# A change to a kernel

A Trainium2 kernel in raw Bass. Each change is traced through the code before it is run; then its result is given, and at the end why.

## The inputs

From the reference program:

~~~python
kernel_name = 'mk_vit_tower_cls_d4_tok_img256_r4_1f2343'
~~~

The reference program's inputs, by name, type and shape:

~~~text
x: float32 [2, 64, 128, 64]
cls_tok: float32 [1, 1, 64]
L0_tok_W: float32 [64, 1152]
L0_attn_Wqkv: float32 [64, 192]
L0_attn_Wproj: float32 [64, 64]
L0_attn_bproj: float32 [64]
L0_attn_ln_g: float32 [64]
L0_attn_ln_b: float32 [64]
L0_attn_Wg1: float32 [64, 16]
L0_attn_bg1: float32 [16]
L0_attn_Wg2: float32 [16, 64]
L0_attn_bg2: float32 [64]
L0_ffn_gate_w: float32 [64, 8]
L0_ffn_gate_b: float32 [8]
L0_ffn_w1: float32 [8, 64, 256]
L0_ffn_b1: float32 [8, 256]
L0_ffn_w2: float32 [8, 256, 64]
L0_ffn_b2: float32 [8, 64]
L1_attn_gamma: float32 [64]
L1_attn_beta: float32 [64]
L1_attn_Wq: float32 [64, 256]
L1_attn_Wk: float32 [64, 256]
L1_attn_Wv: float32 [64, 256]
L1_attn_Wg: float32 [64, 256]
L1_attn_bg: float32 [256]
L1_attn_Wo: float32 [256, 64]
L1_attn_bo: float32 [64]
L1_ffn_Wg: float32 [64, 8]
L1_ffn_bg: float32 [8]
L1_ffn_W1: float32 [8, 64, 128]
L1_ffn_b1: float32 [8, 128]
L1_ffn_W2: float32 [8, 128, 64]
L1_ffn_b2: float32 [8, 64]
L2_attn_dt: float32 [64, 16]
L2_attn_B_w: float32 [16, 64]
L2_attn_C_w: float32 [64, 16]
L2_attn_conv_w: float32 [64, 1, 4]
L2_attn_conv_b: float32 [64]
L2_attn_in_w: float32 [128, 64]
L2_attn_in_b: float32 [128]
L2_attn_out_w: float32 [64, 64]
L2_attn_out_b: float32 [64]
L2_attn_gamma: float32 [64]
L2_attn_beta: float32 [64]
L2_ffn_router_w1: float32 [64, 32]
L2_ffn_router_b1: float32 [32]
L2_ffn_router_w2: float32 [32, 6]
L2_ffn_router_b2: float32 [6]
L2_ffn_expert_w1: float32 [6, 64, 64]
L2_ffn_expert_b1: float32 [6, 64]
L2_ffn_expert_w2: float32 [6, 64, 64]
L2_ffn_expert_b2: float32 [6, 64]
L2_ffn_expert_w3: float32 [6, 64, 64]
L2_ffn_expert_b3: float32 [6, 64]
L3_attn_position_states: float32 [1, 2048, 64]
L3_attn_W_in: float32 [256, 64]
L3_attn_conv_w: float32 [128, 4]
L3_attn_conv_b: float32 [128]
L3_attn_W_x: float32 [48, 128]
L3_attn_W_dt: float32 [128, 16]
L3_attn_b_dt: float32 [128]
L3_attn_A_log: float32 [128, 16]
L3_attn_Dp: float32 [128]
L3_attn_W_out: float32 [64, 128]
L3_attn_W_lin: float32 [64, 64]
L3_attn_b_lin: float32 [64]
L3_attn_ln1_g: float32 [64]
L3_attn_ln1_b: float32 [64]
L3_attn_W_exp: float32 [128, 64]
L3_attn_b_exp: float32 [128]
L3_attn_W_sq: float32 [64, 128]
L3_attn_b_sq: float32 [64]
L3_attn_ln2_g: float32 [64]
L3_attn_ln2_b: float32 [64]
L3_ffn_Wg: float32 [64, 8]
L3_ffn_bg: float32 [8]
L3_ffn_bias: float32 [8]
L3_ffn_W1: float32 [8, 64, 128]
L3_ffn_b1: float32 [8, 128]
L3_ffn_W2: float32 [8, 128, 64]
L3_ffn_b2: float32 [8, 64]
~~~

## The kernel

This version passes the check below. Parts that the changes do not touch are left out, as marked.

~~~python
import concourse.bass as bass
from concourse import mybir
from contextlib import ExitStack
F32 = mybir.dt.float32
BF16 = mybir.dt.bfloat16
F32R = mybir.dt.float32r
ALU = mybir.AluOpType
ACT = mybir.ActivationFunctionType
AX = mybir.AxisListType
NB = 2
D = 64
P = NB * D
NTOK = 1025
NCH, CH = 3, 342
TP = NCH * CH
NT, TT = 9, 114
NV, NN = 64, 16
CAPACITY = 321
EPS = 1e-5
LAST = NTOK - (NCH - 1) * CH
# ... lines 21 to 27 stand in the diff
    [("a1_g", 1), ("a1_b", 1), ("a1_wq", 256), ("a1_wk", 256), ("a1_wv", 256), ("a1_wg", 512), ("a1_bg", 2),
     ("a1_wo", 128), ("a1_bo", 1), ("tdiff", 128), ("f1_gate", 16), ("f1_gbias", 16), ("f1_b2", 128)],
# ... lines 30 to 48 left out
class Steps:
    def __init__(self, sem):
        self.sem = sem
        self.n = 0
    def mark(self, instruction):
        self.n += 1
        instruction.then_inc(self.sem, 1)
        return self.n
    def settle(self, engine, instruction):
        engine.wait_ge(self.sem, self.mark(instruction))
class Chip:
    def __init__(self, nc, ctx):
        self.nc, self.ctx = nc, ctx
        def sb(name, shape, dt=F32):
            return ctx.enter_context(nc.sbuf_tensor(name, shape, dt))
# ... lines 64 to 77 stand in the diff
    def sem(self, name):
        return self.nc.alloc_semaphore(name)
# ... lines 80 to 92 left out
    def w(self, name, rows=128, first=0, cols=None, row0=0):
        at, n = COL[name]
        return self.small[row0:row0 + rows, at + first:at + first + (n - first if cols is None else cols)]
    def need(self, engine, group):
        engine.wait_ge(self.small_loaded[group], 16)
def chunk(t, c):
    return t[:, c * CH:(c + 1) * CH]
def chunks(t):
    return t.rearrange("p (c n) -> p c n", n=CH)
def norm_tensor(chip, k, src, ready=None):
    nc, pe = chip.nc, chip.nc.tensor
# ... lines 104 to 125 stand in the diff
        act_func_set_id=table_set, name=nc.get_next_instruction_name(), engine=mybir.EngineType.Activation))
def norm_scalar(chip, k, twice=False):
    nc, a = chip.nc, chip.nc.scalar
    eps = chip.w("eps", first=1 if twice else 0, cols=1)
# ... lines 130 to 136 stand in the diff
                             scale=1.0 + EPS if twice else 1.0).then_inc(chip.ln_log, 1)
        a.wait_ge(chip.ln_log, NCH * k + c + 1)
        nc.scalar.activation(chunk(chip.rs, c), chunk(chip.sq, c), ACT.Exp,
                             scale=-0.5).then_inc(chip.ln_rstd, 1)
def tokenise(chip, x, xedge, tokw, cls2, small):
    nc = chip.nc
    with ExitStack() as ctx:
        def sb(name, shape):
            return ctx.enter_context(nc.sbuf_tensor(name, shape, F32))
# ... lines 146 to 180 left out
        def _(pe):
            pe.wait_ge(s_w, 16)
            chip.need(pe, 0)
            dft = chip.w("dft", rows=18)
            for d in range(D):
                for half in range(2):
                    last = nc.tensor.matmul(pw[64 * half:64 * half + 64, 8 * d:8 * d + 8], tw[:, d, :],
                                            dft[:, 8 * half:8 * half + 8], start=True, stop=True)
            last.then_inc(s_wp, 1)
            pe.wait_ge(s_wl, 1)
            pe.wait_ge(s_e, 16)
            for r in range(4):
                last = nc.tensor.matmul(pe_edge, wl[:, r].rearrange("p t d -> p (t d)"),
                                        xe[:, :, :].rearrange("p b v -> p (b v)"), start=(r == 0), stop=(r == 3))
            last.then_inc(s_edge, 1)
            for b in range(NB):
                for j in range(2):
                    pe.wait_ge(s_x[b][j], 16)
                    for r in range(4):
                        last = nc.tensor.matmul(chip.psum[:, 2 * b + j, :], wl[:, r].rearrange("p t d -> p (t d)"),
                                                xt[:, b, 8 * j:8 * j + 8, r, :], start=(r == 0), stop=(r == 3))
                    last.then_inc(s_conv, 1)
        @block.vector
        def _(v):
            nc.vector.memset(chip.h[:, NTOK:TP], 0.0).then_inc(s_hi, 1)
            v.wait_ge(s_wp, 1)
            nc.vector.tensor_copy(wl[:, :, :, :], pw.rearrange("p (d t r) -> p r t d", t=2, r=4)).then_inc(s_wl, 1)
            for b in range(NB):
                hv = chip.h[64 * b:64 * b + 64, 1:NTOK].rearrange("p (v n) -> p n v", n=NN)
                v.wait_ge(s_lo, 2 * b + 2)
                for n0, n1, src in ((0, 7, chip.psum[64:128, 2 * b, NV:8 * NV]),
                                    (7, 15, chip.psum[64:128, 2 * b + 1, :])):
                    nc.vector.tensor_tensor(hv[:, n0:n1, :], src.rearrange("p (m v) -> p m v", v=NV),
                                            hv[:, n0:n1, :], ALU.add).then_inc(s_hi, 1)
# ... lines 215 to 218 left out
def linear_attention(chip):
    nc = chip.nc
    k_ln = chip.next_norm()
    with ExitStack() as ctx:
        def sb(name, shape):
            return ctx.enter_context(nc.sbuf_tensor(name, shape, F32))
        xn, ke, q, g = sb("xn", [P, TP]), sb("ke", [P, TP]), sb("q", [P, TP]), sb("g", [P, TP])
# ... lines 226 to 232 stand in the diff
             "rstd2", "k", "xn", "gate1", "gate1_act", "gate2", "v", "v_sb", "neg_max", "kexp", "q", "q_sb",
             "kt", "kt_sb", "context", "context_sb", "out", "gated", "proj"))
        s_step = chip.stage_sem("a0_dve_step")
# ... lines 236 to 238 left out
        pa, pb, pc = chip.pa, chip.pb, chip.pc
        @block.tensor
        def _(pe):
            norm_tensor(chip, k_ln, chip.h)
            chip.need(pe, 1)
            for c in range(NCH):
                pe.wait_ge(chip.ln_out, NCH * k_ln + c + 1)
                nc.tensor.matmul(pa[:, c, 0:CH], chip.w("a0_wk"), chunk(chip.xl, c), start=True, stop=True).then_inc(s_k, 1)
            pe.wait_ge(s_r2, NCH)
            for j in range(NT):
                last = nc.tensor.matmul(pb[0:TT, j // 3, 128 * (j % 3):128 * (j % 3) + 128],
                                        chip.xl[:, TT * j:TT * j + TT], chip.w("a0_wv"), start=True, stop=True)
            last.then_inc(s_v, 1)
# ... lines 252 to 262 left out
            for j in range(NT):
                last = nc.tensor.transpose(pb[0:TT, j // 3, 128 * (j % 3):128 * (j % 3) + 128],
                                           ke[:, TT * j:TT * j + TT], chip.w("ident"))
            last.then_inc(s_kt, 1)
# ... lines 267 to 274 left out
            for j in range(NT):
                last = nc.tensor.matmul(pc[:, 0, 0:128], kt[:, j, :], vt[:, j, :], start=(j == 0), stop=(j == NT - 1))
            last.then_inc(s_cx, 1)
# ... lines 278 to 285 left out
        def _(act):
            norm_scalar(chip, k_ln)
            for c in range(NCH):
# ... lines 289 to 291 left out
                nc.scalar.activation(chunk(rs2, c), chunk(sq2, c), ACT.Exp, scale=-0.5).then_inc(s_r2, 1)
            act.wait_ge(s_nmax, 1)
            for c in range(NCH):
                n = LAST if c == NCH - 1 else CH
                nc.scalar.activation(ke[:, c * CH:c * CH + n], pa[:, c, 0:n], ACT.Exp, bias=nmax[:, :],
                                     accum_out=ksum[:, c:c + 1]).then_inc(s_ke, 1)
            for c in range(NCH):
                act.wait_ge(s_g1, c + 1)
                nc.scalar.activation(hg[:, c * CH:(c + 1) * CH], pc[0:32, c % 2, 0:CH], ACT.Gelu,
                                     bias=chip.w("a0_bg1", rows=32)).then_inc(s_hg, 1)
# ... lines 302 to 304 left out
            for c in range(NCH):
                act.wait_ge(s_g2, c + 1)
                nc.scalar.activation(chunk(g, c), pc[:, c % 2, 0:CH], ACT.Sigmoid,
                                     bias=chip.w("a0_bg2")).then_inc(s_gate, 1)
# ... lines 309 to 316 stand in the diff
                last = steps.mark(nc.vector.reduce_max(kmax[:, c:c + 1], pa[:, c, 0:n], AX.X))
            v.wait_ge(s_step, last)
# ... lines 319 to 325 stand in the diff
            v.wait_ge(s_v, 1)
            nc.vector.tensor_copy(vt[:, :, :].rearrange("p (c j) n -> p c j n", c=3), pb[0:TT, :, 0:384].rearrange("p c (j n) -> p c j n", n=128)
# ... lines 328 to 335 left out
            nc.vector.scalar_tensor_tensor(cx[:, :], pc[:, 0, 0:128], kinv[:, 1:2], chip.w("a0_mask"),
# ... lines 337 to 341 left out
            for c in range(NCH):
                v.wait_ge(s_p, c + 1)
                nc.vector.scalar_tensor_tensor(chunk(chip.h, c), pb[:, c, 0:CH], chip.w("a0_bproj"),
                                               chunk(chip.h, c), ALU.add, ALU.add).then_inc(s_step, 1)
def route_vector(chip, steps, r, kind, n_e, group_bias2, s):
# ... lines 347 to 370 left out
    def spread():
        nc.vector.tensor_tensor(r["d"][:, :, :], lg[:, :, :], over_experts(m1), ALU.subtract).then_inc(s["d"], 1)
# ... lines 373 to 432 left out
HS_RING = 3
LEAD = 2
BARRED_WORD = (40 + 127) << 7
def experts2(chip, name, slab, group, n_e, hc, func, kind):
    nc = chip.nc
    k_ln = chip.next_norm()
# ... lines 439 to 446 left out
    with ExitStack() as ctx:
        def sb(nm, shape, dt=F32):
            return ctx.enter_context(nc.sbuf_tensor(nm, shape, dt))
# ... lines 450 to 468 left out
        pa, pb, pc = chip.pa, chip.pb, chip.pc
# ... lines 470 to 486 left out
        def _(pe):
# ... lines 488 to 510 left out
            def first(i, n):
# ... lines 512 to 516 left out
                for b in range(NB):
                    out = hidden[m % 2][:, b, 0:CH]
                    for part in range(2):
                        last = nc.tensor.matmul(out, wsp[:, k, part, 128 * h:128 * h + 128], chunk(xsp[:, b], c),
                                                start=(part == 0), stop=(part == 1 and weighted))
                    if not weighted:
                        last = nc.tensor.matmul(out, sel(i, k, b), chunk(r["rows16"][0:sel_rows], c), start=False, stop=True)
                last.then_inc(s["first"], 1)
                if weighted:
                    pe.wait_ge(s["spread_sb"], 2 * nu * i + m + 1)
                    nc.tensor.matmul(gate_bank[m % 2][:, 0:CH], sel(i, k, 0), chunk(r["rows16"][0:sel_rows], c),
                                     start=True, stop=True).then_inc(s["spread"], 1)
            def second(i, n):
# ... lines 530 to 536 left out
                for b in range(NB):
                    last = nc.tensor.matmul(out[64 * b:64 * b + 64, 0:CH], second_w[:, k, 64 * h:64 * h + 64], hs[:, n % HS_RING, b, :],
                                            start=weighted, stop=weighted, skip_group_check=True)
                last.then_inc(s["second"], 1)
# ... lines 541 to 555 left out
        def _(act):
            norm_scalar(chip, k_ln)
            act.wait_ge(chip.ln_out, NCH * (k_ln + 1))
            for b in range(NB):
                half = slice(64 * b, 64 * b + 64)
                nc.scalar.activation(xsp[half, b], chip.xl[half, :], ACT.Copy).then_inc(s["high"], 1)
# ... lines 562 to 567 left out
            with act.Fori(0, pairs) as i:
                for n in range(2 * nu):
                    k, c, h = unit(n)
                    if weighted:
                        act.wait_ge(s["spread"], 2 * nu * i + n + 1)
# ... lines 573 to 579 left out
                    nc.scalar.activation(hs[:, n % HS_RING], hidden[n % 2][:, :, 0:CH], func,
                                         bias=col(k, h)).then_inc(s["act"], 1)
            if kind == "switch":
                for c in range(NCH):
                    act.wait_ge(s["prob"], c + 1)
                    nc.scalar.activation(chunk(probs, c), pb[:, c, 0:CH], ACT.Copy).then_inc(s["prob_sb"], 1)
# ... lines 586 to 592 stand in the diff
            for b in range(NB):
                own, other = slice(64 * b, 64 * b + 64), slice(64 - 64 * b, 128 - 64 * b)
                nc.vector.tensor_tensor(xsp[other, b], chip.xl[own, :], xsp[own, b].bitcast(F32),
                                        ALU.subtract).then_inc(s["low"], 1)
            v.wait_ge(s["rows"], 1)
            if kind == "switch":
# ... lines 599 to 603 left out
                steps.settle(v, nc.vector.tensor_scalar(thr[:, :], pc[0:e2, 0, 0:1], -1.0, float(CAPACITY), ALU.mult, ALU.add))
# ... lines 605 to 607 left out
                nc.vector.tensor_scalar(r["rows16"][0:e2, :], cnt[:, :], 1.0, None, ALU.subtract).then_inc(s["rows_sb"], 1)
            else:
# ... lines 610 to 613 left out
                else:
                    nc.vector.tensor_copy(chunks(r["rows"][0:k_rows]), pb[0:k_rows, :, 0:CH]).then_inc(s["rows_sb"], 1)
                    nc.vector.tensor_scalar(chunks(r["rows16"][0:k_rows]), pb[0:k_rows, :, 0:CH], 1.0, None,
                                            ALU.subtract).then_inc(s["rows_sb"], 1)
# ... lines 618 to 622 left out
            def split_weights(i, k):
# ... lines 624 to 626 left out
                nc.vector.tensor_tensor(wsp[:, k, 1], of_expert(i, k, 0, hid), wsp[:, k, 0].bitcast(F32),
                                        ALU.subtract).then_inc(s["wsplit"], 1)
# ... lines 629 to 672 left out
def row_attention(chip):
    nc = chip.nc
    k_ln = chip.next_norm()
# ... lines 676 to 678 left out
    with ExitStack() as ctx:
        def sb(name, shape):
            return ctx.enter_context(nc.sbuf_tensor(name, shape, F32))
# ... lines 682 to 684 left out
        prod = sb("a1prod", [P, NB, hc])
# ... lines 686 to 689 left out
        s_mn, s_t, s_ts, s_g, s_gs, s_a, s_red, s_d, s_att, s_wa, s_gp, s_gate, s_o, s_og, s_y, s_h, s_step = (
# ... lines 691 to 693 left out
        pa, pb, pc = chip.pa, chip.pb, chip.pc
        units = [(s, k, c) for s in range(NB) for k in range(2) for c in range(NCH)]
        @block.tensor
        def _(pe):
            norm_tensor(chip, k_ln, chip.h)
            chip.need(pe, 2)
            for j in range(NT):
                pe.wait_ge(s_mn, 4)
                last = nc.tensor.transpose(pa[0:TT, j // 3, 128 * (j % 3):128 * (j % 3) + 128],
                                           mn[:, TT * j:TT * j + TT], chip.w("ident"))
            last.then_inc(s_t, 1)
# ... lines 705 to 713 left out
            for j in range(NT):
                last = nc.tensor.matmul(pc[:, 0, 0:128], mt[:, j, :], mt[:, j, :], start=(j == 0), stop=(j == NT - 1))
            last.then_inc(s_g, 1)
# ... lines 717 to 736 left out
            for s in range(NB):
                for c in range(NCH):
                    for k in range(2):
                        pe.wait_ge(s_og, 6 * s + 3 * k + c + 1)
                        last = nc.tensor.matmul(pa[64 * s:64 * s + 64, c, 0:CH], chip.w("a1_wo", first=64 * k, cols=64),
                                                g[:, s, k, c * CH:(c + 1) * CH], start=(k == 0), stop=(k == 1))
                    last.then_inc(s_y, 1)
        @block.scalar
        def _(act):
            norm_scalar(chip, k_ln, twice=True)
            chip.need(act, 2)
            for u, (s, k, c) in enumerate(units):
                if u == 3:
                    act.wait_ge(s_g, 1)
                    nc.scalar.activation(gram[:, :], pc[:, 0, 0:128], ACT.Copy).then_inc(s_gs, 1)
                if u == 9:
                    act.wait_ge(s_d, 1)
                    nc.scalar.activation(att[:, :, :], pc[:, 1, 0:NB * n_heads].rearrange("p (s h) -> p s h", s=NB),
                                         ACT.Sigmoid, scale=scale).then_inc(s_att, 1)
                act.wait_ge(s_gp, u + 1)
                nc.scalar.activation(g[:, s, k, c * CH:(c + 1) * CH], pb[:, u % 3, 0:CH], ACT.Sigmoid,
                                     bias=chip.w("a1_bg", first=k, cols=1)).then_inc(s_gate, 1)
# ... lines 759 to 765 stand in the diff
                nc.vector.tensor_scalar(chunk(mn, c), chunk(chip.xl, c), chip.w("a1_g"), chip.w("a1_b"),
                                        ALU.mult, ALU.add).then_inc(s_mn, 1)
            v.wait_ge(s_mn, 3)
            nc.vector.memset(mn[:, NTOK:TP], 0.0).then_inc(s_mn, 1)
# ... lines 770 to 772 left out
            for s in range(NB):
                v.wait_ge(s_a, s + 1)
                steps.settle(v, nc.vector.tensor_tensor(prod[:, s, :], pa[:, s, 0:hc], chip.w("a1_wk"), ALU.mult))
            nc.vector.tensor_reduce(red[:, :, :], prod[:, :, :].rearrange("p s (h c) -> p s h c", c=c_head), AX.X,
                                    ALU.add).then_inc(s_red, 1)
            v.wait_ge(s_att, 1)
            for s in range(NB):
                last = nc.vector.tensor_tensor(wa[:, s, :].rearrange("p (h c) -> p h c", c=c_head),
                                               chip.w("a1_wv").rearrange("p (h c) -> p h c", c=c_head),
                                               att[:, s, :].unsqueeze(2).to_broadcast([P, n_heads, c_head]), ALU.mult)
            last.then_inc(s_wa, 1)
            for u, (s, k, c) in enumerate(units):
# ... lines 785 to 787 left out
                nc.vector.tensor_tensor(gs, pc[:, u % 2, 0:CH], gs, ALU.mult).then_inc(s_og, 1)
# ... lines 789 to 792 left out
def scan_attention(chip):
    nc = chip.nc
    k_ln = chip.next_norm()
    ns = 32
    with ExitStack() as ctx:
        def sb(name, shape):
            return ctx.enter_context(nc.sbuf_tensor(name, shape, F32))
# ... lines 800 to 804 left out
        acc, col = sb("a2acc", [P, 2 * NCH]), sb("a2col", [P, 6])
        s_xp, s_xps, s_res, s_ress, s_conv, s_da, s_das, s_db, s_y, s_y2, s_y2s, s_p, s_o, s_m, s_negm, s_sq, s_v, s_vl, s_rs, s_h, s_step = (
# ... lines 807 to 810 left out
        pa, pb, pc = chip.pa, chip.pb, chip.pc
        @block.tensor
        def _(pe):
            norm_tensor(chip, k_ln, chip.h)
            chip.need(pe, 3)
            for c in range(NCH):
                pe.wait_ge(chip.ln_out, NCH * k_ln + c + 1)
                nc.tensor.matmul(pa[:, c, 0:CH], chip.w("a2_wxp"), chunk(chip.xl, c), start=True, stop=True).then_inc(s_xp, 1)
            for c in range(NCH):
                nc.tensor.matmul(pb[:, c, 0:CH], chip.w("a2_wres"), chunk(chip.xl, c), start=True, stop=True).then_inc(s_res, 1)
# ... lines 821 to 836 left out
            nc.tensor.matmul(pc[:, 0, 0:NCH], chip.w("chmean"), acc[:, 0:NCH], start=True, stop=True).then_inc(s_m, 1)
            pe.wait_ge(s_sq, 1)
            nc.tensor.matmul(pc[:, 1, 0:1], chip.w("chmean"), col[:, 1:2], start=True, stop=True).then_inc(s_v, 1)
        @block.scalar
        def _(act):
            norm_scalar(chip, k_ln)
            for c in range(NCH):
                act.wait_ge(s_xp, c + 1)
                nc.scalar.activation(xp[:, 3 + c * CH:3 + (c + 1) * CH], pa[:, c, 0:CH], ACT.Identity,
                                     bias=chip.w("a2_bxp")).then_inc(s_xps, 1)
            for c in range(NCH):
                act.wait_ge(s_da, c + 1)
                nc.scalar.activation(da[:, c * CH:(c + 1) * CH], pa[0:ns, c, 0:CH], ACT.Exp).then_inc(s_das, 1)
            for c in range(NCH):
# ... lines 851 to 857 stand in the diff
            act.wait_ge(s_vl, 1)
            nc.scalar.activation(col[:, 3:4], col[:, 2:3], ACT.Exp, scale=-0.5).then_inc(s_rs, 1)
        @block.vector
        def _(v):
# ... lines 862 to 868 stand in the diff
                a = c * CH
# ... lines 870 to 898 left out
            nc.vector.tensor_reduce(col[:, 0:1], pc[:, 0, 0:NCH], AX.X, ALU.add, negate=True).then_inc(s_negm, 1)
# ... lines 900 to 903 left out
            nc.vector.tensor_tensor(chip.h[:, 0:NTOK], chip.h[:, 0:NTOK], o[:, 0:NTOK], ALU.add).then_inc(s_h, 1)
def experts3(chip, slab):
    nc = chip.nc
    k_ln = chip.next_norm()
# ... lines 908 to 910 left out
    with ExitStack() as ctx:
        def sb(nm, shape, dt=F32):
            return ctx.enter_context(nc.sbuf_tensor(nm, shape, dt))
# ... lines 914 to 922 left out
        pa, pb, pc = chip.pa, chip.pb, chip.pc
# ... lines 924 to 933 left out
        def _(pe):
            norm_tensor(chip, k_ln, chip.h)
            chip.need(pe, 3)
            for c in range(NCH):
                pe.wait_ge(chip.ln_out, NCH * k_ln + c + 1)
                nc.tensor.matmul(pa[0:64, c, 0:CH], chip.w("f2_rw1"), chunk(chip.xl, c), start=True, stop=True).then_inc(s["router"], 1)
            pe.wait_ge(s["router_sb"], NCH)
            for j in range(NT):
                last = nc.tensor.matmul(pc[0:TT, 1, e2 * j:e2 * j + e2], rh[:, TT * j:TT * j + TT],
                                        chip.w("f2_gate", rows=64), start=True, stop=True)
            last.then_inc(s["logits"], 1)
            pe.wait_ge(s["gates"], 1)
            for j in range(NT):
                last = nc.tensor.transpose(pb[0:k_rows, j // 3, TT * (j % 3):TT * (j % 3) + TT], r["tg"][:, j, :],
                                           chip.w("ident", rows=TT, cols=TT))
            last.then_inc(s["rows"], 1)
# ... lines 950 to 970 left out
            def pair(i, last_pair):
                for n in range(2 * nu):
# ... lines 973 to 978 left out
                    nc.tensor.matmul(pa[:, c, 0:CH], ws[:, k, 256:384], hg[:, n % ring, :], start=False, stop=False,
                                     skip_group_check=True).then_inc(s["third"], 1)
# ... lines 981 to 988 left out
        def _(act):
            norm_scalar(chip, k_ln)
            for c in range(NCH):
                act.wait_ge(s["router"], c + 1)
                nc.scalar.activation(rh[:, c * CH:(c + 1) * CH], pa[0:64, c, 0:CH], ACT.Relu,
                                     bias=chip.w("f2_rb1", rows=64)).then_inc(s["router_sb"], 1)
            route_scalar(chip, r, "probs", s)
            act.sem_inc(s["act"], ring)
            with act.Fori(0, pairs) as i:
                for n in range(2 * nu):
# ... lines 999 to 1001 left out
                    nc.scalar.activation(h1[:, n % ring, :], pc[:, n % ring, 0:CH], ACT.Relu,
                                         bias=ws[:, k, 384:385]).then_inc(s["act"], 1)
# ... lines 1004 to 1010 stand in the diff
            nc.vector.tensor_copy(chunks(r["rows"][:, :]), pb[0:k_rows, :, 0:CH]).then_inc(s["rows_sb"], 1)
# ... lines 1012 to 1026 left out
def mamba(chip, selbc):
    nc = chip.nc
    k_ln, k_ln1, k_ln2 = chip.next_norm(), chip.next_norm(), chip.next_norm()
    n_s = 16
    with ExitStack() as ctx:
        def sb(name, shape, dt=F32):
            return ctx.enter_context(nc.sbuf_tensor(name, shape, dt))
        sel = sb("a3sel", [128, n_s * 2 * 128], BF16)
        xs = sb("a3xs", [128, NB, 3 + TP])
        xc, z, dt, u = (sb("a3" + n, [128, NB, TP]) for n in ("xc", "z", "dt", "u"))
# ... lines 1037 to 1040 left out
        bcp = sb("a3bcp", [128, NB, TP], BF16)
        an, ddp = sb("a3an", [128, n_s]), sb("a3ddp", [128, 128])
        da, hst, cs, pr = (sb("a3" + n, [128, 2, TP]) for n in ("da", "hst", "cs", "pr"))
        dbx = sb("a3dbx", [128, 2, TP])
        m1 = sb("a3m1", [P, TP])
        r1, n1 = sb("a3r1", [P, TP]), sb("a3n1", [P, TP])
        names = ("sel_loaded", "xs", "xs_sb", "z", "z_sb", "conv", "xc", "dbl", "dbl_sb", "dt", "abs", "exp", "log",
                 "dt_pos", "dt_done", "parts", "aexp", "a", "dp", "u", "b_spread", "c_spread", "da", "dbx", "scan",
                 "c_sb", "prod", "summed", "start", "yo", "wout", "wout_sb", "wlin", "r1", "n1", "up", "up_sb",
                 "down", "r2", "n2", "h", "step")
        s = {x: chip.stage_sem("a3_" + x) for x in names}
        block = ctx.enter_context(nc.Block())
# ... lines 1053 to 1058 stand in the diff
        @block.tensor
        def _(pe):
            norm_tensor(chip, k_ln, chip.h)
            chip.need(pe, 4)
            pe.wait_ge(chip.ln_out, NCH * (k_ln + 1))
            for b, c in bc:
                nc.tensor.matmul(bank[b][:, c, 0:CH], chip.w("a3_win", first=128 * b, cols=128), chunk(chip.xl, c),
                                 start=True, stop=True).then_inc(s["xs"], 1)
            for n, (b, c) in enumerate(bc):
                pe.wait_ge(s["xs_sb"], n + 1)
                nc.tensor.matmul(bank[b][:, c, 0:CH], chip.w("a3_win", first=256 + 128 * b, cols=128),
                                 chunk(chip.xl, c), start=True, stop=True).then_inc(s["z"], 1)
            for n, (b, c) in enumerate(bc):
                pe.wait_ge(s["z_sb"], n + 1)
                pe.wait_ge(s["xc"], b + 1)
                nc.tensor.matmul(bank[b][0:48, c, 0:CH], chip.w("a3_wx"), chunk(xc[:, b], c), start=True,
                                 stop=True).then_inc(s["dbl"], 1)
            for n, (b, c) in enumerate(bc):
# ... lines 1077 to 1079 left out
            pe.wait_ge(s["sel_loaded"], 16)
            pe.wait_ge(s["parts"], 2)
# ... lines 1082 to 1107 stand in the diff
                    nc.tensor.matmul(pa[:, c, 0:CH], ddp[:, :], chunk(xc[:, b], c), start=True, stop=False,
# ... lines 1109 to 1118 stand in the diff
                                 start=True, stop=True).then_inc(s["wout"], 1)
            for c in range(NCH):
# ... lines 1121 to 1132 stand in the diff
        @block.scalar
        def _(act):
            norm_scalar(chip, k_ln)
            chip.need(act, 4)
            nc.scalar.activation(an[:, :], chip.w("a3_alog"), ACT.Exp).then_inc(s["aexp"], 1)
            for n, (b, c) in enumerate(bc):
# ... lines 1139 to 1141 left out
            for n, (b, c) in enumerate(bc):
                act.wait_ge(s["z"], n + 1)
                nc.scalar.activation(chunk(z[:, b], c), bank[b][:, c, 0:CH], ACT.Silu).then_inc(s["z_sb"], 1)
            for b in range(NB):
                act.wait_ge(s["conv"], b + 1)
                nc.scalar.activation(xc[:, b], xc[:, b], ACT.Silu).then_inc(s["xc"], 1)
            for n, (b, c) in enumerate(bc):
                act.wait_ge(s["dbl"], n + 1)
                nc.scalar.activation(chunk(dbl[:, b], c), bank[b][0:48, c, 0:CH], ACT.Copy).then_inc(s["dbl_sb"], 1)
            for b in range(NB):
                act.wait_ge(s["dt"], NCH * (b + 1))
                nc.scalar.activation(chunks(t1[:, b]), bank[b][:, :, 0:CH], ACT.Abs, bias=chip.w("a3_bdt")).then_inc(s["abs"], 1)
# ... lines 1154 to 1157 left out
            for b in range(NB):
                act.wait_ge(s["exp"], b + 1)
                nc.scalar.activation(da[:, b], t1[:, b], ACT.Ln, bias=chip.w("eps", first=2, cols=1)).then_inc(s["log"], 1)
            act.wait_ge(s["a"], 1)
            act.wait_ge(s["dt_done"], NB)
            act.sem_inc(s["c_sb"], 2)
            for b in range(NB):
                with act.Fori(0, n_s // 2) as i:
                    for k in range(2):
                        g = n_s * b + k
                        act.wait_ge(s["scan"], 2 * i + g + 1)
                        nc.scalar.activation(da[:, k], dt[:, b], ACT.Exp, scale=an[:, bass.ds(2 * i + k, 1)]
                                             ).then_inc(s["da"], 1)
                        act.wait_ge(s["prod"], 2 * i + g + 1)
                        for c in range(NCH):
                            act.wait_ge(s["c_spread"], 6 * i + 3 * g + c + 1)
                            nc.scalar.activation(chunk(cs[:, k], c), pc[:, (3 * k + c) % 2, 0:CH], ACT.Copy
                                                 ).then_inc(s["c_sb"], 1)
            for c in range(NCH):
# ... lines 1177 to 1183 stand in the diff
            norm_scalar(chip, k_ln2)
        @block.gpsimd
        def _(pool):
            pool.sem_inc(s["prod"], 2)
            for b in range(NB):
                with pool.Fori(0, n_s // 2) as i:
                    for k in range(2):
                        g = n_s * b + k
                        pool.wait_ge(s["scan"], 2 * i + g + 1 + 2)
                        pool.wait_ge(s["c_sb"], 6 * i + 3 * g + 3 + 2)
                        pool.wait_ge(s["summed"], 2 * i + g + 1)
                        nc.gpsimd.tensor_tensor(pr[:, k], hst[:, k], cs[:, k], ALU.mult).then_inc(s["prod"], 1)
        @block.vector
        def _(v):
# ... lines 1198 to 1204 stand in the diff
            nc.vector.tensor_scalar(an[:, :], an[:, :], -1.0, None, ALU.mult).then_inc(s["a"], 1)
            for b in range(NB):
                v.wait_ge(s["xs_sb"], NCH * (b + 1))
                steps.settle(v, nc.vector.tensor_scalar(xc[:, b], xs[:, b, 0:TP], chip.w("a3_convw", cols=1),
                                                        chip.w("a3_convb"), ALU.mult, ALU.add))
                for k in range(1, 4):
                    i = nc.vector.scalar_tensor_tensor(xc[:, b], xs[:, b, k:k + TP], chip.w("a3_convw", first=k, cols=1),
                                                       xc[:, b], ALU.mult, ALU.add)
# ... lines 1213 to 1217 left out
            steps.settle(v, nc.vector.tensor_copy(bcp[0:32], dbl[0:32]))
            steps.settle(v, nc.vector.tensor_tensor(rem[:, :, :], dbl[0:32], bcp[0:32], ALU.subtract))
# ... lines 1220 to 1222 left out
            nc.vector.tensor_copy(bcp[64:96], rem[:, :, :]).then_inc(s["parts"], 1)
# ... lines 1224 to 1242 left out
            v.sem_inc(s["summed"], 2)
            v.sem_inc(s["dbx"], 1)
            for b in range(NB):
                with v.Fori(0, n_s // 2) as i:
                    for k in range(2):
                        g = n_s * b + k
# ... lines 1249 to 1254 left out
                        v.wait_ge(s["prod"], 2 * i + g + 1)
                        nc.vector.tensor_tensor_scan(hst[:, k], da[:, k], dbx[:, k], 0.0, ALU.mult, ALU.add
                                                     ).then_inc(s["scan"], 1)
                v.wait_ge(s["summed"], n_s * (b + 1) + 2)
                nc.vector.tensor_tensor(chunks(u[:, b]), pa[:, :, 0:CH], chunks(z[:, b]), ALU.mult).then_inc(s["yo"], 1)
            for c in range(NCH):
# ... lines 1261 to 1281 stand in the diff
        work = [
            lambda: tokenise(chip, t["x"], t["xedge"], t["tokw"], t["cls2"], t["small"]),
# ... lines 1284 to 1295 left out
        s_out = chip.sem("out_written")
        with nc.Block() as block:
            @block.sync
            def _(sp):
                sp.dma_start(out, chip.h[:, 0:NTOK]).then_inc(s_out, 16)
                sp.wait_ge(s_out, 16)
def pack(i):
# ... lines 1303 to 1305 left out
    def put(name, a, row0=0):
        at, n = COL[name]
        a = np.asarray(a)
        if a.ndim == 1:
            a = a[:, None]
        assert a.shape[1] == n, (name, a.shape)
        small[row0:row0 + a.shape[0], at:at + n] = a
    def bd(w):
        w = np.asarray(w)
        z = np.zeros((2 * w.shape[0], 2 * w.shape[1]), f)
        z[:w.shape[0], :w.shape[1]] = w
        z[w.shape[0]:, w.shape[1]:] = w
        return z
    def two(v):
        return np.concatenate([np.asarray(v), np.asarray(v)])
    def one_seq(w):
        w = np.asarray(w)
        return bd(w)
# ... lines 1324 to 1326 left out
    ang = 2 * np.pi * k * p / 16
    dft = np.concatenate([np.cos(ang), -np.sin(ang)], 0) / 4
# ... lines 1329 to 1334 stand in the diff
    put("a0_wq", bd(wqkv[:, 0:64]))
    put("a0_wk", bd(wqkv[:, 64:128]))
    put("a0_wv", bd(wqkv[:, 128:192]))
    put("a0_wproj", bd(i["L0_attn_Wproj"]))
    put("a0_wg1", bd(i["L0_attn_Wg1"]))
    put("a0_wg2", bd(i["L0_attn_Wg2"]))
    put("a0_mask", np.kron(np.eye(16), np.ones((8, 8))).astype(f))
# ... lines 1342 to 1348 left out
    def parts(b2, n):
        return np.concatenate([bd(b2)] * n, 0)
# ... lines 1351 to 1353 left out
    sel = np.zeros((2, 128), f)
# ... lines 1355 to 1499 left out
~~~

## The check

Each version is built for the chip and then run in the instruction-level simulator with its race detector on. The run must end, and the outputs must be finite and agree with the reference within bounds. A version can fail by a data race, a semaphore race, a deadlock, NaN or inf, wrong values, a read of memory that it has not written, or a refusal by the build. The simulator fills memory that was never written with NaN and refuses most reads of bytes that still belong to an earlier tile.

## Change 1, to the kernel above

~~~diff
--- before.py
+++ after.py
@@ -21,7 +21,7 @@
 SERIES_BELOW = 2.0 ** -6
 FLT_MAX = 3.4028234663852886e38
 GROUPS = [
-    [("dft", 16), ("mean", 128), ("eps", 3), ("ident", 128)],
+    [("dft", 16), ("mean", 128), ("centre", 128), ("eps", 3), ("ident", 128)],
     [("a0_wk", 128), ("a0_wq", 128), ("a0_wv", 128), ("a0_wproj", 128), ("a0_wg1", 32), ("a0_wg2", 128),
      ("a0_mask", 128), ("a0_g", 1), ("a0_b", 1), ("a0_bproj", 1), ("a0_bg1", 1), ("a0_bg2", 1),
      ("f0_gate", 16), ("f0_gbias", 16), ("f0_b2", 128), ("seqsel", 128), ("rev8", 16), ("rev6", 12), ("shift", 16)],
@@ -64,14 +64,12 @@
         self.small = sb("small", [128, NSMALL])
         self.h = sb("h", [P, TP])
         self.xl = sb("xl", [P, TP])
-        self.xc = sb("xc", [P, TP])
         self.sq = sb("sq", [P, TP])
         self.rs = sb("rs", [P, TP])
         self.psum = ctx.enter_context(nc.psum_tensor("psum", [128, 8, 512], F32))
         self.pa, self.pb, self.pc = self.psum[:, 0:3], self.psum[:, 3:6], self.psum[:, 6:8]
         self.small_loaded = [self.sem(f"small_loaded{g}") for g in range(len(GROUPS))]
-        self.ln_mean, self.ln_centred = self.sem("ln_mean"), self.sem("ln_centred")
-        self.ln_square, self.ln_var = self.sem("ln_square"), self.sem("ln_var")
+        self.ln_centred, self.ln_square, self.ln_var = self.sem("ln_centred"), self.sem("ln_square"), self.sem("ln_var")
         self.ln_log, self.ln_rstd, self.ln_out = self.sem("ln_log"), self.sem("ln_rstd"), self.sem("ln_out")
         self.norms = 0
         self.stage_sems, self.cleared = [], []
@@ -104,22 +102,20 @@
     for c in range(NCH):
         if ready is not None:
             pe.wait_ge(ready, c + 1)
-        nc.tensor.matmul(chip.pa[:, c, 0:CH], chip.w("mean"), chunk(src, c),
-                         start=True, stop=True).then_inc(chip.ln_mean, 1)
+        nc.tensor.matmul(chip.pa[:, c, 0:CH], chip.w("centre"), chunk(src, c),
+                         start=True, stop=True).then_inc(chip.ln_centred, 1)
     for c in range(NCH):
         pe.wait_ge(chip.ln_square, NCH * k + c + 1)
         nc.tensor.matmul(chip.pb[:, c, 0:CH], chip.w("mean"), chunk(chip.sq, c),
                          start=True, stop=True).then_inc(chip.ln_var, 1)
-def norm_vector(chip, k, src, out):
+def norm_vector(chip, k, out, then=None):
     nc, v = chip.nc, chip.nc.vector
     for c in range(NCH):
-        v.wait_ge(chip.ln_mean, NCH * k + c + 1)
-        nc.vector.tensor_tensor(chunk(chip.xc, c), chunk(src, c), chip.pa[:, c, 0:CH],
-                                ALU.subtract).then_inc(chip.ln_centred, 1)
-    for c in range(NCH):
         v.wait_ge(chip.ln_rstd, NCH * k + c + 1)
-        nc.vector.tensor_tensor(chunk(out, c), chunk(chip.xc, c), chunk(chip.rs, c),
+        nc.vector.tensor_tensor(chunk(out, c), chip.pa[:, c, 0:CH], chunk(chip.rs, c),
                                 ALU.mult).then_inc(chip.ln_out, 1)
+        if then is not None:
+            then(c)
 EXP_LN, GELU = 6, 10
 def load_functions(nc, table_set):
     nc.scalar.add_instruction(mybir.InstLoadActFuncSet(
@@ -130,7 +126,7 @@
     load_functions(nc, EXP_LN)
     for c in range(NCH):
         a.wait_ge(chip.ln_centred, NCH * k + c + 1)
-        nc.scalar.activation(chunk(chip.sq, c), chunk(chip.xc, c), ACT.Square).then_inc(chip.ln_square, 1)
+        nc.scalar.activation(chunk(chip.sq, c), chip.pa[:, c, 0:CH], ACT.Square).then_inc(chip.ln_square, 1)
     for c in range(NCH):
         a.wait_ge(chip.ln_var, NCH * k + c + 1)
         nc.scalar.activation(chunk(chip.sq, c), chip.pb[:, c, 0:CH], ACT.Ln, bias=eps,
@@ -226,7 +222,7 @@
         vt, kt = sb("vt", [TT, NT, 128]), sb("kt", [TT, NT, 128])
         hg = sb("hg", [32, TP])
         kmax, nmax, ksum, kinv = sb("kmax", [P, NCH]), sb("nmax", [P, 1]), sb("ksum", [P, NCH]), sb("kinv", [P, 2])
-        rs2, sq2 = sb("rs2", [P, TP]), sb("sq2", [P, TP])
+        rs2, sq2, xc = sb("rs2", [P, TP]), sb("sq2", [P, TP]), sb("centred", [P, TP])
         cx = sb("cx", [P, 128])
         (s_r2, s_k, s_xn, s_g1, s_hg, s_g2, s_v, s_vt, s_nmax, s_ke, s_q, s_qs, s_kt, s_kts, s_cx, s_cxs, s_o,
          s_og, s_p) = (chip.stage_sem("a0_" + n) for n in (
@@ -309,8 +305,12 @@
         @block.vector
         def _(v):
             steps = Steps(s_step)
-            norm_vector(chip, k_ln, chip.h, chip.xl)
+            for c in range(NCH):
+                v.wait_ge(chip.ln_square, NCH * k_ln + c + 1)
+                last = steps.mark(nc.vector.tensor_copy(chunk(xc, c), pa[:, c, 0:CH]))
+            norm_vector(chip, k_ln, chip.xl)
             chip.need(v, 1)
+            v.wait_ge(s_step, last)
             for c in range(NCH):
                 v.wait_ge(s_k, c + 1)
                 n = LAST if c == NCH - 1 else CH
@@ -319,7 +319,7 @@
             nc.vector.tensor_reduce(nmax[:, :], kmax[:, :], AX.X, ALU.max, negate=True).then_inc(s_nmax, 1)
             for c in range(NCH):
                 v.wait_ge(s_r2, c + 1)
-                steps.settle(v, nc.vector.tensor_tensor(chunk(xn, c), chunk(chip.xc, c), chunk(rs2, c), ALU.mult))
+                steps.settle(v, nc.vector.tensor_tensor(chunk(xn, c), chunk(xc, c), chunk(rs2, c), ALU.mult))
                 nc.vector.tensor_scalar(chunk(xn, c), chunk(xn, c), chip.w("a0_g"), chip.w("a0_b"),
                                         ALU.mult, ALU.add).then_inc(s_xn, 1)
             nc.vector.memset(ke[:, NTOK:TP], 0.0).then_inc(s_ke, 1)
@@ -586,7 +586,7 @@
         @block.vector
         def _(v):
             steps = Steps(s["step"])
-            norm_vector(chip, k_ln, chip.h, chip.xl)
+            norm_vector(chip, k_ln, chip.xl)
             chip.need(v, group)
             assert route_vector(chip, steps, r, kind, n_e, name == "f3", s) == n_gates
             v.wait_ge(s["high"], NB)
@@ -759,7 +759,7 @@
         @block.vector
         def _(v):
             steps = Steps(s_step)
-            norm_vector(chip, k_ln, chip.h, chip.xl)
+            norm_vector(chip, k_ln, chip.xl)
             chip.need(v, 2)
             for c in range(NCH):
                 v.wait_ge(chip.ln_out, NCH * k_ln + c + 1)
@@ -851,7 +851,7 @@
                 act.wait_ge(s_res, c + 1)
                 nc.scalar.activation(chunk(res, c), pb[:, c, 0:CH], ACT.Silu, bias=chip.w("a2_bres")).then_inc(s_ress, 1)
             act.wait_ge(s_negm, 1)
-            nc.scalar.activation(chip.xc[:, 0:NTOK], o[:, 0:NTOK], ACT.Square, bias=col[:, 0:1],
+            nc.scalar.activation(chip.sq[:, 0:NTOK], o[:, 0:NTOK], ACT.Square, bias=col[:, 0:1],
                                  accum_out=col[:, 1:2]).then_inc(s_sq, 1)
             act.wait_ge(s_v, 1)
             nc.scalar.activation(col[:, 2:3], pc[:, 1, 0:1], ACT.Ln, bias=chip.w("eps", cols=1)).then_inc(s_vl, 1)
@@ -862,7 +862,7 @@
             steps = Steps(s_step)
             nc.vector.memset(xp[:, 0:3], 0.0).then_inc(s_xps, 1)
             steps.settle(v, nc.vector.memset(zero[:, :], 0.0))
-            norm_vector(chip, k_ln, chip.h, chip.xl)
+            norm_vector(chip, k_ln, chip.xl)
             chip.need(v, 3)
             for c in range(NCH):
                 v.wait_ge(s_xps, c + 2)
@@ -1004,7 +1004,7 @@
         @block.vector
         def _(v):
             steps = Steps(s["step"])
-            norm_vector(chip, k_ln, chip.h, chip.xl)
+            norm_vector(chip, k_ln, chip.xl)
             chip.need(v, 3)
             route_vector(chip, steps, r, "probs", n_e, False, s)
             v.wait_ge(s["rows"], 1)
@@ -1053,6 +1053,7 @@
         pa, pb, pc = chip.pa, chip.pb, chip.pc
         bank = [pa, pb]
         bc = [(b, c) for b in range(NB) for c in range(NCH)]
+        cb = [(c, b) for c in range(NCH) for b in range(NB)]
         @block.sync
         def _(sp):
             sp.dma_start(sel[:, :], selbc.bitcast(BF16)).then_inc(s["sel_loaded"], 16)
@@ -1082,26 +1083,30 @@
             pe.wait_ge(s["dp"], 1)
             pe.wait_ge(s["dt_pos"], NB)
             pe.wait_ge(s["abs"], NB)
-            def spread(b, i, k):
+            def spread_b(b, i, k):
                 g = n_s * b + k
                 pe.wait_ge(s["dbx"], 2 * i + g + 1)
                 for c in range(NCH):
                     last = nc.tensor.matmul(pb[:, c, 0:CH], sel[:, bass.ds(i * 512 + 256 * k, 128)],
                                             chunk(bcp[:, b], c), start=True, stop=True)
                 last.then_inc(s["b_spread"], 1)
-                for c in range(NCH):
-                    pe.wait_ge(s["c_sb"], 6 * i + 3 * g + c + 1)
-                    nc.tensor.matmul(pc[:, (3 * k + c) % 2, 0:CH], sel[:, bass.ds(i * 512 + 256 * k + 128, 128)],
-                                     chunk(bcp[:, b], c), start=True, stop=True).then_inc(s["c_spread"], 1)
-            def add_up(b, i, k):
-                pe.wait_ge(s["prod"], 2 * i + n_s * b + k + 1 + 2)
-                for c in range(NCH):
-                    last = nc.tensor.matmul(pa[:, c, 0:CH], chip.w("ident"), chunk(pr[:, k], c), start=False,
-                                            stop=False, skip_group_check=True)
-                last.then_inc(s["summed"], 1)
-            for b in range(NB):
-                spread(b, 0, 0)
-                spread(b, 0, 1)
+            def spread_c(b, i, k, c):
+                g = n_s * b + k
+                pe.wait_ge(s["c_sb"], 6 * i + 3 * g + c + 1)
+                nc.tensor.matmul(pc[:, (3 * k + c) % 2, 0:CH], sel[:, bass.ds(i * 512 + 256 * k + 128, 128)],
+                                 chunk(bcp[:, b], c), start=True, stop=True).then_inc(s["c_spread"], 1)
+            def add_up(b, i, k, c):
+                if c == 0:
+                    pe.wait_ge(s["prod"], 2 * i + n_s * b + k + 1 + 2)
+                last = nc.tensor.matmul(pa[:, c, 0:CH], chip.w("ident"), chunk(pr[:, k], c), start=False,
+                                        stop=False, skip_group_check=True)
+                if c == NCH - 1:
+                    last.then_inc(s["summed"], 1)
+            for b in range(NB):
+                for k in range(2):
+                    spread_b(b, 0, k)
+                    for c in range(NCH):
+                        spread_c(b, 0, k, c)
                 if b:
                     pe.wait_ge(s["yo"], b)
                 for c in range(NCH):
@@ -1109,10 +1114,16 @@
                                      skip_group_check=True)
                 with pe.Fori(0, n_s // 2 - 1) as i:
                     for k in range(2):
-                        spread(b, i + 1, k)
-                        add_up(b, i, k)
+                        spread_b(b, i + 1, k)
+                        spread_c(b, i + 1, k, 0)
+                        spread_c(b, i + 1, k, 1)
+                        add_up(b, i, k, 0)
+                        spread_c(b, i + 1, k, 2)
+                        add_up(b, i, k, 1)
+                        add_up(b, i, k, 2)
                 for k in range(2):
-                    add_up(b, n_s // 2 - 1, k)
+                    for c in range(NCH):
+                        add_up(b, n_s // 2 - 1, k, c)
             for b, c in bc:
                 pe.wait_ge(s["yo"], b + 1)
                 nc.tensor.matmul(pb[64 * b:64 * b + 64, c, 0:CH], chip.w("a3_wout"), chunk(u[:, b], c),
@@ -1121,12 +1132,12 @@
                 pe.wait_ge(s["wout_sb"], c + 1)
                 nc.tensor.matmul(pa[:, c, 0:CH], chip.w("a3_wlin"), chunk(m1, c), start=True, stop=True).then_inc(s["wlin"], 1)
             norm_tensor(chip, k_ln1, r1, s["r1"])
-            for b, c in bc:
-                pe.wait_ge(s["n1"], NCH)
+            for c, b in cb:
+                pe.wait_ge(s["n1"], c + 1)
                 nc.tensor.matmul(bank[b][:, c, 0:CH], chip.w("a3_wexp", first=128 * b, cols=128), chunk(n1, c),
                                  start=True, stop=True).then_inc(s["up"], 1)
-            for b, c in bc:
-                pe.wait_ge(s["up_sb"], 2 * NCH)
+            for c, b in cb:
+                pe.wait_ge(s["up_sb"], 2 * (c + 1))
                 nc.tensor.matmul(pa[64 * b:64 * b + 64, c, 0:CH], chip.w("a3_wsq"), chunk(t1[:, b], c),
                                  start=True, stop=True).then_inc(s["down"], 1)
             norm_tensor(chip, k_ln2, r1, s["r2"])
@@ -1177,7 +1188,7 @@
                 act.wait_ge(s["wout"], NCH + c + 1)
                 nc.scalar.activation(chunk(m1, c), pb[:, c, 0:CH], ACT.Copy).then_inc(s["wout_sb"], 1)
             norm_scalar(chip, k_ln1)
-            for n, (b, c) in enumerate(bc):
+            for n, (c, b) in enumerate(cb):
                 act.wait_ge(s["up"], n + 1)
                 nc.scalar.activation(chunk(t1[:, b], c), bank[b][:, c, 0:CH], ACT.Relu, bias=chip.w("a3_bexp")
                                      ).then_inc(s["up_sb"], 1)
@@ -1198,7 +1209,7 @@
             steps = Steps(s["step"])
             steps.settle(v, nc.vector.memset(xs[:, :, 0:3], 0.0))
             nc.vector.memset(bcp[96:128], 0.0).then_inc(s["parts"], 1)
-            norm_vector(chip, k_ln, chip.h, chip.xl)
+            norm_vector(chip, k_ln, chip.xl)
             chip.need(v, 4)
             nc.vector.tensor_scalar(ddp[:, :], chip.w("ident"), chip.w("a3_dp"), None, ALU.mult).then_inc(s["dp"], 1)
             v.wait_ge(s["aexp"], 1)
@@ -1261,21 +1272,21 @@
                 v.wait_ge(s["wlin"], c + 1)
                 nc.vector.scalar_tensor_tensor(chunk(r1, c), pa[:, c, 0:CH], chip.w("a3_blin"), chunk(chip.xl, c),
                                                ALU.add, ALU.add).then_inc(s["r1"], 1)
-            norm_vector(chip, k_ln1, r1, n1)
-            for c in range(NCH):
+            def affine1(c):
                 v.wait_ge(chip.ln_out, NCH * k_ln1 + c + 1)
                 nc.vector.tensor_scalar(chunk(n1, c), chunk(n1, c), chip.w("a3_g1"), chip.w("a3_b1"), ALU.mult, ALU.add
                                         ).then_inc(s["n1"], 1)
-            for c in range(NCH):
-                v.wait_ge(s["down"], NCH + c + 1)
+            norm_vector(chip, k_ln1, n1, affine1)
+            for c in range(NCH):
+                v.wait_ge(s["down"], 2 * (c + 1))
                 nc.vector.scalar_tensor_tensor(chunk(r1, c), pa[:, c, 0:CH], chip.w("a3_bsq"), chunk(n1, c),
                                                ALU.add, ALU.add).then_inc(s["r2"], 1)
-            norm_vector(chip, k_ln2, r1, n1)
-            for c in range(NCH):
+            def affine2(c):
                 v.wait_ge(chip.ln_out, NCH * k_ln2 + c + 1)
                 steps.settle(v, nc.vector.tensor_scalar(chunk(n1, c), chunk(n1, c), chip.w("a3_g2"), chip.w("a3_b2"),
                                                         ALU.mult, ALU.add))
                 nc.vector.tensor_tensor(chunk(chip.h, c), chunk(chip.h, c), chunk(n1, c), ALU.add).then_inc(s["h"], 1)
+            norm_vector(chip, k_ln2, n1, affine2)
 def build(nc, t, out, stages=9):
     with ExitStack() as ctx:
         chip = Chip(nc, ctx)
@@ -1329,6 +1340,7 @@
     dft = dft.reshape(18, 2, 2, 4).transpose(0, 2, 1, 3).reshape(18, 16)
     put("dft", dft.astype(f))
     put("mean", bd(np.full((64, 64), 1 / 64, f)))
+    put("centre", bd(np.eye(64, dtype=f) - f(1 / 64)))
     put("eps", np.tile(np.array([[EPS, EPS * EPS, 1.0]], f), (128, 1)))
     put("ident", np.eye(128, dtype=f))
     wqkv = i["L0_attn_Wqkv"]
~~~

### Trace

1. The diff in order.
- GROUPS gains "centre" (128 fp32 columns) in group 0, and `put("centre", …)` fills it.
- `chip.xc` and `ln_mean` go.
- `norm_tensor` writes centred data to pa banks 0-2 and increments `ln_centred`.
- `norm_vector` loses its subtract loop and `src`, multiplies from pa, and takes `then`.
- `norm_scalar` squares from pa.
- `linear_attention` gets a local `xc` filled by three DVE copies.
- Five other stages change the call only; `scan_attention` squares into `chip.sq`.
- mamba: `spread` and `add_up` are split and interleaved; the up/down projections run in `cb` order; the affines move into `then`.

2. Who writes centre? `put("centre", bd(np.eye(64, dtype=f) - f(1 / 64)))` is 128 x 128, matching 128 columns, and it lies in group 0, the group that holds "mean", which the old first matmul read. PE has `chip.need(pe, 0)` in tokenise. The matrix is symmetric, so `lhsT.T @ rhs` gives x minus its sequence's mean over 64 rows. The pad columns of h are zero, so they centre to zero. Column offsets come through `COL[name]`; its construction is left out.

3. Does centred data in pa survive until the multiply? Chunk c uses bank c. PE increments `ln_centred`; ACT waits `NCH*k+c+1`, squares bank c, and increments `ln_square`; PE writes pb bank c; ACT does Ln then Exp, `ln_rstd`; DVE multiplies. For k=0 the waits are 1, 2, 3 in every link. Square c finishes before var c, hence before multiply c, so ACT and DVE never meet in bank c. The multiply takes one PSUM and one SBUF input, which the Trainium skill allows VectorE (at most one tensor input from PSUM).

4. Next writers of pa. `linear_attention`: `pe.wait_ge(chip.ln_out, NCH * k_ln + c + 1)` before wk into bank c. `scan_attention` and `experts3` have the same wait. `row_attention` waits `s_mn` 4, which follows all three multiplies. mamba waits `NCH * (k_ln + 1)`. In `experts2` the first PE lines are left out; nothing printed writes pa earlier.

5. The linear-attention copy. DVE waits `ln_square` c+1 and copies pa bank c to `xc`; ACT's Square of that bank is done, and its next Square is another bank. Marks are 1, 2, 3; `last` is 3. Then the multiplies, then `v.wait_ge(s_step, last)` before `last` is rebound by the reduce_max marks 4-6. `xn` reads `xc` after that wait. Could PE's wk overwrite bank c under copy c? PE waits for multiply c, which follows copy c on DVE; the Trainium skill describes the VectorE queue as strict FIFO, and copies 0-2 are all ahead of multiply 0. The ACT chain needs nothing from DVE, so no cycle arises. Space here: 4104 B moves from chip to stage, plus 512 B of constants; growth is small.

6. `scan_attention` writes `chip.sq[:, 0:NTOK]`. Its earlier readers are PE's var matmuls, covered by ACT's own `ln_var` waits, and ACT's Exp, ahead in ACT order and already consumed through `ln_rstd` before `s_negm` can rise. The output is scratch; only `col[:, 1:2]` is used.

7. mamba scan loop, with unit U = 2i + 16b + k. Spread number m = 3U + c waits `c_sb` m+1; ACT seeds 2, so copy m-2 must be done, and bank m%2 equals `(3k+c)%2`. First trip U=0: `spread_b` for unit 2 waits `dbx` 3, seeded 1, so dbx 0 and 1. `spread_c` (2,0) is m=6 and needs copy 4; (2,1) needs copy 5, both of unit 1, already spread in the prologue. `add_up(0,0)` waits `prod` 3, seeded 2: prod 0. Then (2,2), m=8, needs copy 6, by ACT of unit 2, which waits `prod` 3: prod 0. Does prod 0 need the spread now placed behind it? Pool waits scan 0, copies 0-2 and `summed` 1, seeded 2. It does not.

8. Middle trip, U=8 while spreading 10: m=30 and 31 need copies 28, 29 of unit 9; those copies wait prod 7, which needs summed 6, issued earlier. Then prod 8 needs summed 6 as well. m=32 needs copy 30, which needs prod 8. Last trip i=6, k=1: unit 15 spread, unit 13 summed; the tail adds 14 and 15. For b=1, units 16 and 17 repeat the old prologue order. `summed` is still raised once per unit, on c=2, and PE matmuls complete in program order by the Trainium skill. The pa accumulators and pc spreads occupy different banks, so a pc `start=True` cannot clear pa's bits.

9. Second norm. DVE writes r1 chunk c from pa bank c, then raises `r1`; PE waits `r1` c+1 before centring into bank c, so that read is over. ACT's wout copies from pb precede its Squares. `affine1(c)` waits `ln_out` c+1 after multiply c itself, so it cannot block on a later one, and the in-place n1 read is ordered.

10. Up projection in `cb`: for c=0 PE waits `n1` 1 and writes pa bank 0 and pb bank 0. Multiply 0 has read pa bank 0, and Ln 0 preceded rstd 0 for pb bank 0. ACT may still read pb bank 1 or 2: separate banks. ACT consumes `up` n+1 in the same `cb` order, so counts 1..6 pair exactly.

11. Down: PE waits `up_sb` 2, 4, 6, meaning both halves of chunk c. It writes pa bank c, last read by Relu (c,0). All ups are issued first, so all multiplies are over. DVE waits `down` 2, 4, 6, matching both halves. r1 is rewritten only after the first centring, which precedes `down` on PE.

12. Third norm: PE waits `r2` c+1, after DVE's read of bank c. var writes pb after `ln_square`, with ACT's Relus of pb ahead of Squares. n1 is rewritten after its PE and DVE readers: `down` follows up, and the r2 adds are covered by PE's `r2` wait, on which `ln_centred`, ACT's chain and the `ln_rstd` that DVE waits for depend. `affine2` settles before adding into h.

13. No fault was met. The riskiest new access is the centred value left in pa until the multiply; the waits traced in steps 4 and 10 before the next PE writes of pa close it, with `experts2`'s left-out opening as the remaining doubt. The forecast is a pass.

Verdict before the run: it passes the check (chance of passing: 88 in 100).

### Result

The version passed the check.

## Why change 1 passed

A near version failed with a data race:

~~~text
PsumBankConflict: PSUM bank conflict (core 0): Activation READ(psum) and the earlier DVE READ(psum) both use PSUM bank 0, partitions 0-31, and nothing orders them: the earlier instruction is DVE instruction #16 and engine Activation is only synchronized with DVE instructions through #15.
Prior Instruction I-421 : DVE TensorTensor wait:S[a0_rstd2]>=1 out=[dt.float32@xn_set:[[1026, 128], [1, 342]]] in=[dt.float32@psum_set:[[4096, 128], [1, 342]], dt.float32@rs2_set:[[1026, 128], [1, 342]]] op=AluOpType.mult  update:S[a0_dve_step]++1
[cut]
~~~

From that version to this one:

~~~diff
--- before.py
+++ after.py
@@ -223,5 +223,5 @@
         hg = sb("hg", [32, TP])
         kmax, nmax, ksum, kinv = sb("kmax", [P, NCH]), sb("nmax", [P, 1]), sb("ksum", [P, NCH]), sb("kinv", [P, 2])
-        rs2, sq2 = sb("rs2", [P, TP]), sb("sq2", [P, TP])
+        rs2, sq2, xc = sb("rs2", [P, TP]), sb("sq2", [P, TP]), sb("centred", [P, TP])
         cx = sb("cx", [P, 128])
         (s_r2, s_k, s_xn, s_g1, s_hg, s_g2, s_v, s_vt, s_nmax, s_ke, s_q, s_qs, s_kt, s_kts, s_cx, s_cxs, s_o,
@@ -306,6 +306,10 @@
         def _(v):
             steps = Steps(s_step)
+            for c in range(NCH):
+                v.wait_ge(chip.ln_square, NCH * k_ln + c + 1)
+                last = steps.mark(nc.vector.tensor_copy(chunk(xc, c), pa[:, c, 0:CH]))
             norm_vector(chip, k_ln, chip.xl)
             chip.need(v, 1)
+            v.wait_ge(s_step, last)
             for c in range(NCH):
                 v.wait_ge(s_k, c + 1)
@@ -316,5 +320,5 @@
             for c in range(NCH):
                 v.wait_ge(s_r2, c + 1)
-                steps.settle(v, nc.vector.tensor_tensor(chunk(xn, c), chip.pa[:, c, 0:CH], chunk(rs2, c), ALU.mult))
+                steps.settle(v, nc.vector.tensor_tensor(chunk(xn, c), chunk(xc, c), chunk(rs2, c), ALU.mult))
                 nc.vector.tensor_scalar(chunk(xn, c), chunk(xn, c), chip.w("a0_g"), chip.w("a0_b"),
                                         ALU.mult, ALU.add).then_inc(s_xn, 1)
~~~

The easiest place to break is the second use of the centred values in `linear_attention`. PE reuses pa for `a0_wk` once `chip.ln_out` for that chunk arrives, and later ACT's `ke` Exp reads the same banks. The `xn` multiply comes after both `s_nmax` and `s_r2`.

The copy `nc.vector.tensor_copy(chunk(xc, c), pa[:, c, 0:CH])` is made after `ln_square`, before the multiplies that release `chip.ln_out`. `xn` then reads only SBUF.

The near version read `chip.pa[:, c, 0:CH]` there. The message names I-421, waiting `a0_rstd2>=1`, so chunk 0 and bank 0. ACT is synchronized through DVE #15. I-421 is #16, and the reduce into `nmax` stands directly before it, so #15 is that reduce, the increment ACT's Exp waits for. The ACT instruction is cut; likely it is the `ke` Exp of bank 0.

The deciding rule, from the message and the Trainium skill's PSUM page: two engines' reads of one bank and quadrant must be ordered; reads against reads collide. By the code, the near version also multiplied the key projection instead of centred values.

The trace in hindsight. The forecast was right. Step 5 decided it: the copies follow `ln_square`, precede the multiplies, and `xn` reads `xc`. It did not test a later read of pa against ACT's `ke` Exp, the near version's fault.

Step 1, "Five other stages change the call only": three do; `scan_attention` and mamba change more.

Step 2, "The pad columns of h are zero": there is one pad column (1026 - 1025), zero for the first norm only; linear attention adds `pb` and `a0_bproj` over full chunks into h.

Step 8, "prod 7, which needs summed 6": prod 7 waits `summed` 8, seeded 2, so units 0 to 5; unit 6 is prod 8's need.

Steps 2 and 4 met left-out lines (`COL`, the opening of `experts2`); the simulator pass settles both for this check.

To carry over. When a norm's centred data stays in PSUM, list every later use of it; a use after the bank is handed to other work can no longer read it there (here an SBUF copy made before the release serves), and each remaining PSUM read needs an order against the other engines' reads of that bank and quadrant.
